# A change to a kernel

A Trainium2 kernel in raw Bass for eight cores. Each change is traced through the code before it is run; then its result is given, and at the end why.

## The inputs

The reference program's inputs, by name, type and shape, before any split over the cores:

~~~text
L0_attn_x: float32 [8, 4096, 1024]
L0_attn_W: float32 [1024, 1024]
L0_attn_b: float32 [1024]
L0_ffn_w1: float32 [4096, 1024]
L0_ffn_b1: float32 [4096]
L0_ffn_w2: float32 [1024, 4096]
L0_ffn_b2: float32 [1024]
L1_attn_Wk: float32 [1024, 1024]
L1_attn_Wv: float32 [1024, 1024]
L1_attn_Wo: float32 [1024, 1024]
L1_attn_freqs: float32 [1024]
L1_ffn_W_in: float32 [2040, 1024]
L1_ffn_b_in: float32 [2040]
L1_ffn_W_out: float32 [1024, 2040]
~~~

## The kernel

This version passes the check below. Parts that the changes do not touch are left out, as marked.

~~~python
import contextlib
import math
import numpy as np
import ml_dtypes
import concourse.bass as bass
import concourse.mybir as mybir
from concourse.bass_utils import run_bass_kernel_spmd
F32 = mybir.dt.float32
BF16 = mybir.dt.bfloat16
I32 = mybir.dt.int32
F8 = mybir.dt.float8e4
AF = mybir.ActivationFunctionType
ALU = mybir.AluOpType
AX = mybir.AxisListType
D = 1024
T = 4096
NKT = 8
NTT = 32
NCH = 8
TREE_DEPTH = 7
TREE_PAR = 8
N_NODES = 255
N_INNER = 127
NTILE = 2 * TREE_PAR
# ... lines 25 to 66 left out
def host_prep(inp):
    f32 = np.float32
    cont = np.ascontiguousarray
    c = {}
# ... lines 71 to 77 stand in the diff
    c["WvT"] = cont(inp["L1_attn_Wv"].astype(f32).T)
    c["WoT"] = cont(inp["L1_attn_Wo"].astype(f32).T)
    c["fr_col"] = cont(inp["L1_attn_freqs"].astype(f32).reshape(8, 128).T)
# ... lines 81 to 99 left out
    per_core = [{"x": cont(inp["L0_attn_x"].astype(f32)[i])} for i in range(8)]
# ... lines 101 to 107 stand in the diff
    "bin_col": ([128, NTILE], F32), "WoutT": ([NTILE * 128, 1024], F32),
    "identf": ([128, 128], F32), "ident": ([128, 128], BF16), "band": ([128, 146], F32),
    "eps_col": ([128, 1], F32),
# ... lines 111 to 113 left out
class Ctx:
# ... lines 115 to 138 stand in the diff
    turned = [(t, True) for t in range(s + 1, NCH)]
    plain = [(t, False) for t in range(s + 1)]
    out = []
    while turned or plain:
        if len(turned) >= len(plain):
            out.append(turned.pop(0))
        else:
            out.append(plain.pop(0))
    return out
FILL = [_fill_order(s) for s in range(NCH)]
def _n_turned(s):
# ... lines 150 to 156 stand in the diff
    def at(name, cols, dtype, off):
        return nc.alloc_sbuf_tensor_at("at_" + name, [128, cols], dtype, offset=base + off)
# ... lines 159 to 162 left out
    xn = at("xn", 2 * D, BF16, 160 * K)
# ... lines 164 to 169 left out
    warm = at("warm", 1, F32, 198 * K + 3872)
    rm = at("rm", 32 * 9, F32, 198 * K)
    nm = at("nm", 32, F32, 198 * K + 1152)
    identf = at("identf", 128, F32, 198 * K + 1280)
    onesf = at("onesf", 128, F32, 198 * K + 1792)
    ident = at("ident", 128, BF16, 198 * K + 2304)
# ... lines 176 to 181 left out
    bcol = at("bcol", 8, F32, 198 * K + 3200)
# ... lines 183 to 189 stand in the diff
    xr = at("xr", 2 * D, F32, 88 * K)
    b2bc = at("b2bc", D, F32, 172 * K)
    zp = at("zp", 1024, F32, 188 * K)
    def sem(name):
        return es.enter_context(nc.semaphore("at_" + name))
    es_ps = contextlib.ExitStack()
# ... lines 196 to 204 left out
    ld_c, ld_id, ld_b2 = sem("ld_c"), sem("ld_id"), sem("ld_b2")
    ld_w = [sem("ld_w%d" % g) for g in range(4)]
    ld_x = [sem("ld_x%d" % b) for b in range(4)]
    st_xT = sem("st_xT")
    st_e = [sem("st_e%d" % b) for b in range(4)]
    ld_e = [sem("ld_e%d" % b) for b in range(3)]
    ld_r = [sem("ld_r%d" % b) for b in range(2)]
    st_o = [sem("st_o%d" % b) for b in range(2)]
    pe_tx, pe_f, pe_tf, pe_e, pe_ct = sem("pe_tx"), sem("pe_f"), sem("pe_tf"), sem("pe_e"), sem("pe_ct")
    pe_mr, pe_t, pe_z, pe_c = sem("pe_mr"), sem("pe_t"), sem("pe_z"), sem("pe_c")
    act_sq, act_fe, act_tf = sem("act_sq"), sem("act_fe"), sem("act_tf")
    act_mr, act_x = sem("act_mr"), sem("act_x")
    dve_st, dve_ag, dve_rs, dve_n, dve_tx = sem("dve_st"), sem("dve_ag"), sem("dve_rs"), sem("dve_n"), sem("dve_tx")
    dve_mx, dve_cm, dve_ct, dve_nm, dve_dg = sem("dve_mx"), sem("dve_cm"), sem("dve_ct"), sem("dve_nm"), sem("dve_dg")
# ... lines 219 to 228 stand in the diff
        return (c0, c1 - c0, c0 - lo) if c1 > c0 else None
# ... lines 230 to 238 left out
    def sync_prog(sync):
# ... lines 240 to 256 left out
        for s in range(NCH):
            for pos, (t, turned) in enumerate(FILL[s]):
                g = 8 * s + pos
                a, b = min(s, t), max(s, t)
                for h in range(2):
                    n = 2 * _sb(a, b) + h
                    sync.wait_ge(st_e[n % 4], 16 * (n // 4 + 1))
                if g < 3:
                    sync.wait_ge(pe_e, 4 * _sb(g, 7) + 4)
# ... lines 266 to 272 stand in the diff
        gpsimd.memset(rm[:], -3.0e38).then_inc(gp_0, 1)
# ... lines 274 to 313 left out
        for q in range(NCH):
            for a in range(q + 1):
                for h in range(2):
# ... lines 317 to 319 left out
                    for m, (r, (c0, w, b0)) in enumerate(todo):
                        o = (n % 4) * 1024 + (r % 2) * 512 + c0
                        ins = gpsimd.tensor_add(out=est[:, o:o + w], in0=est[:, o:o + w], in1=band[:, b0:b0 + w])
                        if m == len(todo) - 1:
                            ins.then_inc(gp_band, 1)
                            n_b += 1
# ... lines 326 to 331 stand in the diff
                                total(0, pos)
# ... lines 333 to 336 left out
        def load_r(i):
            gpsimd.dma_start(out=xr[:, (i % 2) * D:(i % 2 + 1) * D], in_=x_dram[i * 128:(i + 1) * 128, :]).then_inc(ld_r[i % 2], 16)
        def add_b2(i):
            gpsimd.wait_ge(ld_r[i % 2], 16 * (i // 2 + 1))
            r = xr[:, (i % 2) * D:(i % 2 + 1) * D]
            gpsimd.tensor_add(out=r, in0=r, in1=b2bc[:]).then_inc(gp_b, 1)
        def row(i):
            gpsimd.wait_ge(dve_o, i + 1)
            gpsimd.dma_start(out=x1p_dram[i * 128:(i + 1) * 128, :],
                             in_=xr[:, (i % 2) * D:(i % 2 + 1) * D]).then_inc(st_o[i % 2], 16)
# ... lines 347 to 359 stand in the diff
            for r in range(4):
                order.append((8 * (r + 1) + 0.5, 1, r))
                if r:
                    order.append((8 * r + 4.5, 2, r))
# ... lines 364 to 377 stand in the diff
            tensor.wait_ge(dve_n, i + 1)
# ... lines 379 to 514 left out
    def act_prog(scalar):
        def root(pair):
            scalar.wait_ge(dve_ag, 2 * pair + 2)
            if pair >= 2:
                scalar.wait_ge(dve_rs, pair - 1)
            b = pair % 2
            v = st[:, b * 32:(b + 1) * 32].rearrange("p (i c) -> p i c", i=2)[:, :, 13]
            scalar.activation(out=sd[:, 2 * b:2 * b + 2], in_=v, func=AF.Sqrt, bias=epsc[:, 0:1]).then_inc(act_sq, 1)
# ... lines 523 to 534 left out
        def keep_m(s):
            scalar.wait_ge(pe_mr, s + 1)
# ... lines 537 to 542 stand in the diff
            if turned:
                ri = _n_turned(s) + sum(FILL[s][p][1] for p in range(pos))
                scalar.wait_ge(ld_e[g % 3], 16 * (g // 3 + 1))
                scalar.wait_ge(dve_nm, s + 1)
                if ri >= 2:
                    scalar.wait_ge(pe_t, 2 * ri - 2)
                else:
                    scalar.wait_ge(pe_f, 8 * NCH)
                    scalar.wait_ge(st_xT, 16 * NCH)
# ... lines 552 to 575 left out
        for q in range(NCH):
# ... lines 577 to 583 left out
            for a in range(q + 1):
                for r in range(4):
                    n = 4 * a + r
# ... lines 587 to 592 stand in the diff
                        for pos in range(8):
# ... lines 594 to 600 left out
    def dve_prog(vector):
# ... lines 602 to 613 left out
        def normalize(pair):
            b = pair % 2
            vector.wait_ge(act_sq, pair + 1)
            vector.reciprocal(out=rs[:, 2 * b:2 * b + 2], in_=sd[:, 2 * b:2 * b + 2]).then_inc(dve_rs, 1)
            for w in range(2):
                i = 2 * pair + w
                if i >= 4:
                    vector.wait_ge(pe_tx, i - 3)
                vector.wait_ge(dve_rs, pair + 1)
                vector.wait_ge(dve_ag, 2 * pair + 2)
                vector.tensor_scalar(out=xn_of(i), in0=xt[:, (i % 4) * D:(i % 4 + 1) * D],
                                     scalar1=st[:, b * 32 + w * 16 + 12:b * 32 + w * 16 + 13],
                                     scalar2=rs[:, 2 * b + w:2 * b + w + 1],
                                     op0=ALU.subtract, op1=ALU.mult).then_inc(dve_n, 1)
# ... lines 628 to 701 left out
        def inverse(s):
            vector.wait_ge(pe_z, s + 1)
            z = zt[:, (s % 2) * 4:(s % 2 + 1) * 4]
            if s < NCH - 1:
# ... lines 706 to 713 left out
                vector.reciprocal(out=inv[:, (s % 2) * 4:(s % 2 + 1) * 4], in_=z).then_inc(dve_inv, 1)
            else:
                vector.reciprocal(out=inv[:, (s % 2) * 4:(s % 2 + 1) * 4], in_=ptf[1][:, 0:4]).then_inc(dve_inv, 1)
        def rows(i):
            s, r = i // 4, i % 4
            vector.wait_ge(pe_c, i + 1)
            vector.wait_ge(gp_b, i + 1)
            vector.wait_ge(dve_inv, s + 1)
# ... lines 722 to 727 stand in the diff
            else:
                less(s, pos)
        vector.memset(epsc[:], LN_EPS).then_inc(dve_0, 1)
# ... lines 731 to 764 left out
        for s in range(NCH):
# ... lines 766 to 768 left out
            order = [(7.0, 2, 0)]
            for pos in range(8):
# ... lines 771 to 778 stand in the diff
                elif s + 1 < NCH:
# ... lines 780 to 788 stand in the diff
    K = 1024
# ... lines 790 to 814 stand in the diff
                                    ("cprod", 8, F32, 4), ("halfpi", 1, F32, 4), ("small", 40, F32, 4),
                                    ("smalli", 8, I32, 4)):
        at(name, cols, dtype, off)
        off += (cols * size + 31) // 32 * 32
    assert base + off <= nc.sbuf_usable_end - 32
    sems = {}
    for name in ("ld_const", "ld_iota", "ld_wv", "ld_wo", "ld_wout", "ld_win0", "ld_win1", "ld_win2", "ld_win3", "ld_xn0", "ld_xn1",
# ... lines 822 to 828 stand in the diff
    fg, fg_sem = ctx.fg, ctx.fg_sem
    fg_wv, fg_win, fg_wout, fg_wo, fg_xn = fg["wv"], fg["win"], fg["wout"], fg["wo"], fg["xn"]
    cosu, sinu, ang, turn_, turni, iota = fg["cosu"], fg["sinu"], fg["ang"], fg["turn"], fg["turni"], fg["iota"]
    freq, halfpi, rot, small, smalli, fg_ones = fg["freq"], fg["halfpi"], fg["rot"], fg["small"], fg["smalli"], fg["ones"]
    fg_const, fg_iota, fg_t, fg_act, fg_chain = (fg_sem["ld_const"], fg_sem["ld_iota"], fg_sem["dve_t"], fg_sem["act_t"],
                                                 fg_sem["dve_chain"])
# ... lines 835 to 866 stand in the diff
    st_x = [sem("st_x%d" % b) for b in range(4)]
# ... lines 868 to 874 stand in the diff
    xn1_out = xn1_dram.rearrange("p (k t) -> p k t", k=NKT)
    def sync_prog(sync):
        d = ctx.t
        def load_xc(q):
# ... lines 879 to 896 stand in the diff
                sync.wait_ge(dve_t, j + 1)
# ... lines 898 to 902 left out
            if i < NTT:
                if i == 1:
                    sync.dma_start(out=freq[:], in_=d["d_fr_col"]).then_inc(fg_const, 16)
                    sync.dma_start(out=halfpi[:], in_=d["d_halfpi"]).then_inc(fg_const, 16)
# ... lines 907 to 917 stand in the diff
                sync.wait_ge(dve_x, i + 1)
                sync.dma_start(out=x1_dram[i * 128:(i + 1) * 128, :], in_=xo[:, (i % 4) * D:(i % 4 + 1) * D]).then_inc(st_x[i % 4], 16)
                if i == 4 * (NCH - 1):
                    sync.wait_ge(pe_h, NTT * NCH)
                    load_xn1(1)
# ... lines 923 to 939 stand in the diff
# ... lines 940 to 943 left out
        gpsimd.wait_ge(pe_h, NTT * NCH)
        gpsimd.dma_start(out=fg_wout[:].rearrange("p (k n) -> p k n", k=NTILE),
                         in_=d["d_WoutT"].rearrange("(k p) n -> p k n", p=128)).then_inc(fg_sem["ld_wout"], 16)
        gpsimd.wait_ge(pe_o, NTT)
# ... lines 948 to 950 left out
    def pe_prog(tensor):
        def turn(i):
# ... lines 953 to 955 left out
            else:
                tensor.wait_ge(dve_a2, 1)
            dst = pt[i % 2].bitcast(BF16)
            for k in range(NKT):
# ... lines 960 to 1029 stand in the diff
            scalar.wait_ge(dve_b, i + 1)
            scalar.activation(out=c[:, 14:15], in_=c[:, 13:14], func=AF.Sqrt, bias=epsc[:, 0:1]).then_inc(act_q, 1)
        def table(h):
            c = slice(h * 2048, (h + 1) * 2048)
            scalar.wait_ge(fg_t, 1 + h)
            scalar.activation(out=sinu[:, c], in_=ang[:], func=AF.Sin).then_inc(fg_act, 1)
            scalar.wait_ge(fg_act, 3 * h + 1)
            scalar.activation(out=ang[:], in_=ang[:], func=AF.Abs).then_inc(fg_act, 1)
            scalar.wait_ge(fg_act, 3 * h + 2)
            scalar.activation(out=cosu[:, c], in_=ang[:], func=AF.Sin, scale=-1.0, bias=halfpi[:, 0:1]).then_inc(fg_act, 1)
        def table_ends():
            scalar.wait_ge(fg_t, 3)
            scalar.activation(out=rot[:, 8:16], in_=small[:, 0:8], func=AF.Sin).then_inc(fg_act, 1)
            scalar.activation(out=small[:, 8:16], in_=small[:, 0:8], func=AF.Abs).then_inc(fg_act, 1)
# ... lines 1044 to 1088 stand in the diff
            if c == 0:
                vector.tensor_reduce(out=sum2[:], in_=w, op=ALU.add, axis=AX.X, apply_absolute_value=True).then_inc(dve_2, 1)
            else:
                vector.wait_ge(dve_2, c)
                vector.tensor_reduce(out=a2[:], in_=w, op=ALU.add, axis=AX.X, apply_absolute_value=True).then_inc(dve_p, 1)
                vector.wait_ge(dve_p, c)
# ... lines 1095 to 1108 stand in the diff
        ins.then_inc(dve_a2, 1)
        def keep(i):
            vector.wait_ge(pe_t, i + 1)
            if i >= 2:
                vector.wait_ge(st_n[i % 2], 16 * (i // 2))
            vector.tensor_copy(out=xs[:, (i % 2) * D:(i % 2 + 1) * D], in_=pt[i % 2].bitcast(BF16)[:]).then_inc(dve_t, 1)
        def normalize(i):
            x = xo[:, (i % 4) * D:(i % 4 + 1) * D]
            c = st[:, (i % 2) * 16:(i % 2 + 1) * 16]
            vector.wait_ge(act_q, i + 1)
            vector.reciprocal(out=c[:, 15:16], in_=c[:, 14:15]).then_inc(dve_i, 1)
            vector.wait_ge(dve_i, i + 1)
            if i >= 2:
                vector.wait_ge(pe_t, i - 1)
            vector.tensor_scalar(out=xnb[:, (i % 2) * D:(i % 2 + 1) * D], in0=x, scalar1=c[:, 12:13],
                                 scalar2=c[:, 15:16], op0=ALU.subtract, op1=ALU.mult).then_inc(dve_n, 1)
# ... lines 1125 to 1145 left out
        def table(h):
            if h == 0:
                link(vector.memset(fg_ones[:], 1.0))
                vector.wait_ge(fg_const, 16 * 5)
                vector.wait_ge(fg_iota, 16)
            else:
                vector.wait_ge(fg_act, 3 * h)
            for k in range(4):
                link(vector.tensor_scalar(out=ang[:, k * 512:(k + 1) * 512], in0=iota[:],
                                          scalar1=freq[:, 4 * h + k:4 * h + k + 1], scalar2=None, op0=ALU.mult))
            vector.wait_ge(fg_chain, n_t)
            angles(ang[:], turn_[:], turni[:])
        def table_ends():
            link(vector.tensor_scalar(out=small[:, 0:8], in0=freq[:], scalar1=512.0, scalar2=None, op0=ALU.mult))
            vector.wait_ge(fg_chain, n_t)
            angles(small[:, 0:8], small[:, 16:24], smalli[:])
# ... lines 1162 to 1180 stand in the diff
            vector.wait_ge(dve_g, i + 1)
            vector.tensor_add(out=x, in0=po[i % 2][:], in1=x).then_inc(dve_o, 1)
            vector.wait_ge(dve_o, i + 1)
            vector.bn_stats(out=c[:, 0:6], in_=x[:, 0:512])
# ... lines 1185 to 1193 stand in the diff
    ctx.ff = dict(xnb=xnb, xs=xs, pt1=pt[1], ident=ident, st_n=st_n, st_x=st_x, pe_o=pe_o, pe_t=pe_t, dve_o=dve_o, dve_n=dve_n,
                  dve_t=dve_t)
def stage_fg(ctx, xn1_dram, x1_dram, out_dram):
    nc, bl, es = ctx.nc, ctx.block, ctx.es
    fg, fg_sem, ff = ctx.fg, ctx.fg_sem, ctx.ff
    wv, wo, win, wout, xn = fg["wv"], fg["wo"], fg["win"], fg["wout"], fg["xn"]
    cosu, sinu, vv, prod, sums = fg["cosu"], fg["sinu"], fg["vv"], fg["prod"], fg["sums"]
    acts, dec, paths, need, binc = fg["acts"], fg["dec"], fg["paths"], fg["need"], fg["binc"]
    ones, carry, rot, cprod = fg["ones"], fg["carry"], fg["rot"], fg["cprod"]
# ... lines 1203 to 1214 stand in the diff
    ld_xn = [fg_sem["ld_xn%d" % b] for b in range(2)]
    ld_x1 = [sem("ld_x1%d" % b) for b in range(4)]
    st_out = [sem("st_out%d" % b) for b in range(4)]
    pe_l, pe_m, pe_v, pe_o = sem("pe_l"), sem("pe_m"), sem("pe_v"), sem("pe_o")
    act_s, act_v, act_t = sem("act_s"), sem("act_v"), fg_sem["act_t"]
    dve_dec, dve_msk, dve_ev = sem("dve_dec"), sem("dve_msk"), sem("dve_ev")
    dve_p, dve_q, dve_s, dve_m, dve_r = sem("dve_p"), sem("dve_q"), sem("dve_s"), sem("dve_m"), sem("dve_r")
    gp_c, gp_x, gp_0 = sem("gp_c"), sem("gp_x"), sem("gp_0")
# ... lines 1223 to 1289 left out
                    tensor.wait_ge(ff["dve_o"], NTT - 1)
# ... lines 1291 to 1341 left out
                tensor.wait_ge(ff["dve_o"], NTT)
# ... lines 1343 to 1387 left out
    def dve_prog(vector):
# ... lines 1389 to 1448 left out
        for q in range(NCH):
# ... lines 1450 to 1473 left out
            for h in range(4):
                if q + 1 < NCH:
                    rotor(q + 1, h)
                if h:
# ... lines 1478 to 1484 stand in the diff
    "x1p_h": ([T, D], F32),
# ... lines 1486 to 1491 stand in the diff
    es = contextlib.ExitStack()
    with es:
        dram = {}
        for nm in IN_NAMES:
            shape, dt = CONST_SPECS[nm]
            dram["d_" + nm] = nc.dram_tensor(nm, shape, dt, kind="ExternalInput").ap()
        dram["d_x"] = nc.dram_tensor("x", [T, D], F32, kind="ExternalInput").ap()
        for nm, (shape, dt) in HBM_T.items():
            dram["d_" + nm] = nc.dram_tensor(nm, shape, dt, kind="Internal").ap()
        dram["d_out"] = nc.dram_tensor("out", [T, D], F32, kind="ExternalOutput").ap()
# ... lines 1502 to 1511 stand in the diff
def kernel(**inputs):
# ... lines 1513 to 1518 left out
~~~

## The check

Each version is built for the chip and then run in the instruction-level simulator with its race detector on. The run must end, and the outputs must be finite and agree with the reference within bounds. A version can fail by a data race, a semaphore race, a deadlock, NaN or inf, wrong values, a read of memory that it has not written, or a refusal by the build. The simulator fills memory that was never written with NaN and refuses most reads of bytes that still belong to an earlier tile. The race detector takes semaphore waits and drains, with what follows from them, as order. Queue order serves between TensorE's matmuls and transposes, except in the row-tile case below; on another engine it does not order a compute instruction's write after an earlier compute instruction's read, whatever the distance. It also counts as data races, when nothing orders them, two engines on one PSUM bank and 32-partition quadrant, reads included; two matmuls from different row tiles of one tiling mode into one bank and quadrant; and two Pool instructions in which different Q7 cores both read or both write the same 16 partitions, the cores being counted from each operand's start partition. A wait on an engine's compute instruction covers its earlier compute instructions. Most reads of SBUF or PSUM bytes last written under another tensor's name are refused, padding included.

## Change 1, to the kernel above

~~~diff
--- before.py
+++ after.py
@@ -71,7 +71,8 @@
     _ = inp["L1_attn_Wk"]
     c["Wn"] = cont(inp["L0_attn_W"].astype(f32))
     c["b_col"] = cont(inp["L0_attn_b"].astype(f32).reshape(8, 128).T)
-    c["w1T"] = cont(inp["L0_ffn_w1"].astype(f32).T)
+    c["w1T"] = cont(inp["L0_ffn_w1"].astype(f32).reshape(8, 512, 8, 128).transpose(3, 0, 2, 1).reshape(128, 8 * 4096))
+    c["w1N"] = cont(inp["L0_ffn_w1"].astype(f32).reshape(8, 4, 128, 1024).transpose(2, 0, 1, 3).reshape(128, 8 * 4096))
     c["b1_col"] = cont(inp["L0_ffn_b1"].astype(f32).reshape(32, 128).T)
     c["w2T"] = cont(inp["L0_ffn_w2"].astype(f32).T)
     c["b2_row"] = cont(inp["L0_ffn_b2"].astype(f32).reshape(1, 1024))
@@ -101,7 +102,7 @@
     return c, per_core
 CONST_SPECS = {
     "Wn": ([1024, 1024], F32), "b_col": ([128, 8], F32),
-    "w1T": ([1024, 4096], F32), "b1_col": ([128, 32], F32),
+    "w1T": ([128, 8 * 4096], F32), "w1N": ([128, 8 * 4096], F32), "b1_col": ([128, 32], F32),
     "w2T": ([4096, 1024], F32), "b2_row": ([1, 1024], F32),
     "WvT": ([1024, 1024], F32), "WoT": ([1024, 1024], F32),
     "fr_col": ([128, 8], F32), "WinT": ([1024, NTILE * 128], F32),
@@ -115,24 +116,6 @@
     def __init__(self, nc, es, block):
         self.nc, self.es, self.block = nc, es, block
         self.t = {}
-        self.bar = [es.enter_context(nc.semaphore("bar_" + e)) for e in ("sp", "pe", "dve", "act", "pool")]
-        self.bars = 0
-def barrier(ctx):
-    bl = ctx.block
-    ctx.bars += 1
-    n = ctx.bars
-    def meet(me):
-        def prog(eng):
-            eng.nop().then_inc(ctx.bar[me], 1)
-            for other in range(5):
-                if other != me:
-                    eng.wait_ge(ctx.bar[other], n)
-        return prog
-    bl.sync(meet(0))
-    bl.tensor(meet(1))
-    bl.vector(meet(2))
-    bl.scalar(meet(3))
-    bl.gpsimd(meet(4))
 def _sb(a, b):
     return b * (b + 1) // 2 + a
 def _fill_order(s):
@@ -150,7 +133,7 @@
     return sum(NCH - 1 - r for r in range(s))
 def _n_plain(s):
     return sum(r + 1 for r in range(s))
-def stage_attn(ctx, x_dram, xn_dram, e_dram, x1p_dram):
+def stage_attn(ctx, x_dram, xn_dram, e_dram, x1p_dram, s1_dram):
     nc, bl, es = ctx.nc, ctx.block, ctx.es
     base = (nc.sbuf_base + 31) // 32 * 32
     K = 1024
@@ -183,7 +166,12 @@
     epsc = at("epsc", 1, F32, 198 * K + 3232)
     band = at("band", 146, F32, 198 * K + 3264)
     zc = at("zc", 2 * 512, F32, 202 * K)
-    assert base + 206 * K <= nc.sbuf_usable_end - 32
+    a1 = at("a1", NTT, F32, 207 * K + 256)
+    assert base + 207 * K + 768 <= nc.sbuf_usable_end - 32
+    w1s = [at("w1s0", 4096, BF16, 120 * K), at("w1s1", 4096, BF16, 56 * K)]
+    sg = at("sg", 2 * 2048, F8, 202 * K)
+    sg_b = at("sg_b", 2 * 1024, BF16, 202 * K)
+    w1n = at("w1n", 4096, BF16, 176 * K)
     aT = [at("aT0", 8 * 2048, BF16, 128 * K), at("aT1", 8 * 2048, BF16, 96 * K)]
     a16 = at("a16", 2 * 2048, BF16, 164 * K)
     ein = [at("ein%d" % b, 2048, F32, (64 + 8 * b) * K) for b in range(3)]
@@ -219,10 +207,15 @@
     dve_sub, dve_te = sem("dve_sub"), sem("dve_te")
     dve_inv, dve_o, dve_1, dve_0 = sem("dve_inv"), sem("dve_o"), sem("dve_1"), sem("dve_0")
     gp_0, gp_band, gp_b, gp_z, gp_zp = sem("gp_0"), sem("gp_band"), sem("gp_b"), sem("gp_z"), sem("gp_zp")
+    ld_s = [[sem("ld_s%d%d" % (b, p)) for p in range(2)] for b in range(2)]
+    st_s = [sem("st_s%d" % p) for p in range(2)]
+    ld_n, act_s, dve_a, dve_a1 = sem("ld_n"), sem("act_s"), sem("dve_a"), sem("dve_a1")
     N_C = 3
     def xn_of(i):
         return (xn if i % 4 < 2 else xn2)[:, (i % 2) * D:(i % 2 + 1) * D]
     n_half = 2 * _sb(7, 7) + 2
+    def e_half(a, q, r):
+        return 2 * _sb(a, q) + r // 2
     def bands(a, b, r):
         lo = (4 * a + r) * 128 - 9 - 512 * b
         c0, c1 = max(lo, 0), min(lo + 146, 512)
@@ -266,7 +259,6 @@
                 else:
                     sync.wait_ge(act_x, g - 2)
                 sync.dma_start(out=ein[g % 3][:], in_=e_dram[_sb(a, b)]).then_inc(ld_e[g % 3], 16)
-        sync.wait_ge(st_xT, 16 * NCH)
     bl.sync(sync_prog)
     def pool_prog(gpsimd):
         d = ctx.t
@@ -326,6 +318,16 @@
                             gpsimd.wait_ge(gp_band, n_b)
                     gpsimd.dma_start(out=e_dram[_sb(a, q)][:, h * 1024:(h + 1) * 1024],
                                      in_=est[:, (n % 4) * 1024:(n % 4 + 1) * 1024]).then_inc(st_e[n % 4], 16)
+                    for p in range(2):
+                        c = (n - 3 - 3 * p) // 6
+                        if n == 6 * c + 3 + 3 * p and 0 <= c < 8:
+                            if c >= 2:
+                                gpsimd.wait_ge(act_s, 2 * (c - 2) + p + 1)
+                            gpsimd.dma_start(out=w1s[c % 2][:, p * 2048:(p + 1) * 2048],
+                                             in_=d["d_w1T"][:, (2 * c + p) * 2048:(2 * c + p + 1) * 2048]).then_inc(ld_s[c % 2][p], 16)
+                    if q == NCH - 1 and a == 0 and h == 0:
+                        for p in range(2):
+                            gpsimd.wait_ge(st_s[p], 16 * 8)
                     if q == NCH - 1:
                         for pos in range(8):
                             if 2 * a + h == (11 + 3 * pos) // 2 - 2 * (pos == 7) and not FILL[0][pos][1]:
@@ -347,13 +349,17 @@
             if i and i + 1 < NTT:
                 gpsimd.wait_ge(st_o[(i + 1) % 2], 16 * ((i + 1) // 2))
                 load_r(i + 1)
+        def load_n(c):
+            if c:
+                gpsimd.wait_ge(dve_a, 4 * c)
+            gpsimd.dma_start(out=w1n[:], in_=d["d_w1N"][:, c * 4096:(c + 1) * 4096]).then_inc(ld_n, 16)
         load_r(0)
         load_r(1)
         gpsimd.wait_ge(ld_b2, 16)
         add_b2(0)
         add_b2(1)
         for s in range(NCH):
-            order = []
+            order = [(1.0, 3, 0)]
             for pos in range(8):
                 if s + 1 < NCH and not FILL[s + 1][pos][1]:
                     order.append((3 * pos + 7.5, 0, pos))
@@ -364,14 +370,14 @@
                 elif s:
                     order.append((4.5, 2, 0))
             for _, kind, n in sorted(order):
-                if kind == 0:
+                if kind == 3:
+                    load_n(s)
+                elif kind == 0:
                     total(s + 1, n)
                 elif kind == 1:
                     row(4 * s + n)
                 elif 4 * s + n >= 2:
                     add_b2(4 * s + n)
-        for b in range(2):
-            gpsimd.wait_ge(st_o[b], 16 * NTT // 2)
     bl.gpsimd(pool_prog)
     def pe_prog(tensor):
         def turn_x(i):
@@ -537,6 +543,15 @@
             if s >= 2:
                 scalar.wait_ge(dve_sub, _n_plain(s - 1))
             scalar.copy(out=mrow[:, (s % 2) * 512:(s % 2 + 1) * 512], in_=ptf[0][:]).then_inc(act_mr, 1)
+        def sign1(c, p):
+            scalar.wait_ge(ld_s[c % 2][p], 16 * (c // 2 + 1))
+            if c:
+                scalar.wait_ge(st_s[p], 16 * c)
+            scalar.activation(out=sg[:, p * 2048:(p + 1) * 2048], in_=w1s[c % 2][:, p * 2048:(p + 1) * 2048],
+                              func=AF.Sign, saturate=False).then_inc(act_s, 1)
+        def keep_s(c, p):
+            scalar.wait_ge(act_s, 2 * c + p + 1)
+            scalar.dma_start(out=s1_dram[c][:, p * 1024:(p + 1) * 1024], in_=sg_b[:, p * 1024:(p + 1) * 1024]).then_inc(st_s[p], 16)
         def weigh(s, pos):
             g = 8 * s + pos
             t, turned = FILL[s][pos]
@@ -587,6 +602,15 @@
                     copy_e(a, q, r)
                     if n < 4:
                         copy_tf(4 * q + n)
+                    if r % 2 == 1:
+                        at_half = e_half(a, q, r)
+                        for c in range(8):
+                            for p in range(2):
+                                if at_half == 6 * c + 12 + p:
+                                    keep_s(c, p)
+                            for p in range(2):
+                                if at_half == 6 * c + 11 + p:
+                                    sign1(c, p)
                     if q == NCH - 1:
                         if n == 8:
                             keep_m(0)
@@ -722,6 +746,10 @@
             x = xr[:, (i % 2) * D:(i % 2 + 1) * D]
             vector.scalar_tensor_tensor(out=x, in0=pfe[i % 2][:], scalar=inv[:, (s % 2) * 4 + r:(s % 2) * 4 + r + 1],
                                         in1=x, op0=ALU.mult, op1=ALU.add).then_inc(dve_o, 1)
+        def size1(c, jj):
+            vector.wait_ge(ld_n, 16 * (c + 1))
+            vector.tensor_reduce(out=a1[:, 4 * c + jj:4 * c + jj + 1], in_=w1n[:, jj * 1024:(jj + 1) * 1024], op=ALU.add,
+                                 axis=AX.X, apply_absolute_value=True).then_inc(dve_a, 1)
         def item(s, pos):
             if FILL[s][pos][1]:
                 keep_a(s, pos)
@@ -771,8 +799,12 @@
                 order.append((3 * pos + 5.5, 0, pos))
             for r in range(3):
                 order.append((8 * (r + 1) + 0.5, 1, r))
+            for jj in range(4):
+                order.append((3 * jj + 13.0, 3, jj))
             for _, kind, n in sorted(order):
-                if kind == 1:
+                if kind == 3:
+                    size1(s, n)
+                elif kind == 1:
                     rows(4 * s + n)
                 elif kind == 2:
                     inverse(s)
@@ -780,9 +812,14 @@
                     item(s + 1, n)
             if s + 2 < NCH:
                 spread(s + 2)
+            if s == NCH - 1:
+                vector.wait_ge(dve_a, 4 * NCH)
+                vector.tensor_scalar(out=a1[:], in0=a1[:], scalar1=1.0 / D, scalar2=None, op0=ALU.mult).then_inc(dve_a1, 1)
             rows(4 * s + 3)
     bl.vector(dve_prog)
     es_ps.close()
+    ctx.at = dict(a1=a1, warm=warm, epsc=epsc, st_xT=st_xT, st_s=st_s, st_o=st_o, pe_t=pe_t, pe_c=pe_c, pe_mr=pe_mr, act_mr=act_mr,
+                  dve_te=dve_te, dve_ct=dve_ct, dve_inv=dve_inv, dve_o=dve_o, dve_a=dve_a, dve_a1=dve_a1, gp_b=gp_b, gp_z=gp_z)
 def place_fg(ctx):
     nc, es = ctx.nc, ctx.es
     base = (nc.sbuf_base + 31) // 32 * 32
@@ -790,25 +827,25 @@
     t = {}
     def at(name, cols, dtype, off):
         t[name] = nc.alloc_sbuf_tensor_at("fg_" + name, [128, cols], dtype, offset=base + off)
-    at("wout", NTILE * 1024, BF16, 0)
-    at("wo", NKT * 1024, BF16, 32 * K)
-    at("msk", NTILE * 512, BF16, 48 * K)
-    at("win", NKT * NTILE * 128, BF16, 64 * K)
+    at("wout", NTILE * 1024, BF16, 128 * K)
+    at("wo", NKT * 1024, BF16, 64 * K)
+    at("msk", NTILE * 512, BF16, 80 * K)
+    at("win", NKT * NTILE * 128, BF16, 32 * K)
     at("wv", NKT * 1024, BF16, 96 * K)
     at("cosu", NKT * 512, BF16, 112 * K)
     at("sinu", NKT * 512, BF16, 120 * K)
-    at("xn", 2 * NKT * 512, BF16, 128 * K)
-    at("rr", 2 * NKT * 512, BF16, 144 * K)
-    at("vv", NKT * 512, BF16, 160 * K)
-    at("sums", 2 * 1024, F32, 168 * K)
+    at("xn", 2 * NKT * 512, BF16, 160 * K)
+    at("rr", 2 * NKT * 512, BF16, 0)
+    at("vv", NKT * 512, BF16, 16 * K)
+    at("sums", 2 * 1024, F32, 24 * K)
     at("xo", 4 * D, F32, 176 * K)
     at("prod", 2 * 1024, BF16, 192 * K)
     at("acts", 4 * 512, BF16, 196 * K)
     at("dec", 2 * 512, BF16, 200 * K)
-    at("ang", 2048, F32, 64 * K)
-    at("turn", 2048, F32, 72 * K)
-    at("turni", 2048, I32, 80 * K)
-    at("iota", 512, F32, 88 * K)
+    at("ang", 2048, F32, 32 * K)
+    at("turn", 2048, F32, 40 * K)
+    at("turni", 2048, I32, 48 * K)
+    at("iota", 512, F32, 56 * K)
     off = 205 * K + 256
     for name, cols, dtype, size in (("ones", 512, BF16, 2), ("paths", 256, BF16, 2), ("binc", NTILE, F32, 4),
                                     ("carry", 16, F32, 4), ("rot", 16, F32, 4), ("need", 2, F32, 4), ("freq", NKT, F32, 4),
@@ -822,7 +859,7 @@
                  "act_t", "dve_t", "dve_chain"):
         sems[name] = es.enter_context(nc.semaphore("fg_" + name))
     ctx.fg, ctx.fg_sem = t, sems
-def stage_ffn(ctx, xn_dram, x1p_dram, x1_dram, xn1_dram):
+def stage_ffn(ctx, xn_dram, x1p_dram, s1_dram, x1_dram, xn1_dram):
     nc, bl, es = ctx.nc, ctx.block, ctx.es
     base = (nc.sbuf_base + 31) // 32 * 32
     K = 1024
@@ -835,32 +872,35 @@
     fg_ldxn = [fg_sem["ld_xn0"], fg_sem["ld_xn1"]]
     def at(name, cols, dtype, off):
         return nc.alloc_sbuf_tensor_at("ff_" + name, [128, cols], dtype, offset=base + off)
-    sw1 = at("sw1", NKT * T, F8, 0)
-    sw2 = at("sw2", NTT * 1024, F8, 32 * K)
-    wst = at("wst", 4 * 4096, BF16, 64 * K)
-    xc = at("xc", 2 * NKT * 512, BF16, 128 * K)
-    hC = at("hC", NTT * 512, BF16, 144 * K)
+    hCs = [at("hC%d" % b, NTT * 512, BF16, 32 * b * K) for b in range(2)]
+    sw2 = at("sw2", NTT * 1024, F8, 64 * K)
+    wst = at("wst", 4 * 4096, BF16, 96 * K)
+    sw1 = at("sw1", NKT * T, F8, 128 * K)
+    sw1_b = at("sw1_b", NKT * T // 2, BF16, 128 * K)
+    xc = at("xc", 2 * NKT * 512, BF16, 160 * K)
     xo = at("xo", 4 * D, F32, 176 * K)
     a2 = at("a2", D, F32, 192 * K)
     xnb = at("xnb", 2 * D, BF16, 196 * K)
     xs = at("xs", 2 * D, BF16, 200 * K)
-    ident = at("ident", 128, BF16, 204 * K)
-    ones = at("ones", 128, F32, 204 * K + 256)
-    b1 = at("b1", NTT, F32, 204 * K + 768)
-    a1 = at("a1", NTT, F32, 204 * K + 896)
+    ones = at("ones", 128, F32, 204 * K)
+    b1 = at("b1", NTT, F32, 207 * K + 384)
+    ident = at("ident", 128, BF16, 207 * K + 512)
     st = at("st", 2 * 16, F32, 204 * K + 1024)
     epsc = at("epsc", 2, F32, 204 * K + 1152)
-    sum1 = at("sum1", 2 * 512, F32, 200 * K)
     sum2 = at("sum2", D, F32, 196 * K)
-    assert base + 205 * K + 192 <= nc.sbuf_usable_end - 32
+    assert base + 207 * K + 768 <= nc.sbuf_usable_end - 32
+    att = ctx.at
+    a1, at_st_o, at_dve_o = att["a1"], att["st_o"], att["dve_o"]
+    def hC(q):
+        return hCs[q == 1]
     def sem(name):
         return es.enter_context(nc.semaphore("ff_" + name))
     es_ps = contextlib.ExitStack()
+    po = [es_ps.enter_context(nc.psum_tensor("ff_po%d" % b, [128, 1024], F32)) for b in range(2)]
     ph = [es_ps.enter_context(nc.psum_tensor("ff_ph%d" % b, [128, 512], F32)) for b in range(2)]
     pt = [es_ps.enter_context(nc.psum_tensor("ff_pt%d" % b, [128, 512], F32)) for b in range(2)]
-    po = [es_ps.enter_context(nc.psum_tensor("ff_po%d" % b, [128, 1024], F32)) for b in range(2)]
     ld_c = sem("ld_c")
-    ld_w1 = [sem("ld_w1%d" % c) for c in range(8)]
+    ld_s1 = [sem("ld_s1%d" % c) for c in range(8)]
     ld_w2 = [sem("ld_w2%d" % c) for c in range(8)]
     ld_xc = [sem("ld_xc%d" % b) for b in range(2)]
     ld_x = [sem("ld_x%d" % b) for b in range(4)]
@@ -868,7 +908,7 @@
     st_n = [sem("st_n%d" % b) for b in range(2)]
     pe_a, pe_h, pe_o, pe_t = sem("pe_a"), sem("pe_h"), sem("pe_o"), sem("pe_t")
     act_s, act_h = sem("act_s"), sem("act_h")
-    dve_0, dve_1, dve_2, dve_a1, dve_a2 = sem("dve_0"), sem("dve_1"), sem("dve_2"), sem("dve_a1"), sem("dve_a2")
+    dve_0, dve_2, dve_a2 = sem("dve_0"), sem("dve_2"), sem("dve_a2")
     dve_o, dve_x, dve_b, dve_g = sem("dve_o"), sem("dve_x"), sem("dve_b"), sem("dve_g")
     dve_p, dve_i, dve_n, dve_t, act_q = sem("dve_p"), sem("dve_i"), sem("dve_n"), sem("dve_t"), sem("act_q")
     xn_src = xn_dram.rearrange("p (k t) -> p k t", k=NKT)
@@ -879,18 +919,33 @@
             sync.dma_start(out=xc[:, (q % 2) * 4096:(q % 2 + 1) * 4096].rearrange("p (k t) -> p k t", k=NKT),
                            in_=xn_src[:, :, q * 512:(q + 1) * 512]).then_inc(ld_xc[q % 2], 16)
         def load_x(i):
+            sync.wait_ge(at_st_o[i % 2], 16 * (i // 2 + 1))
             sync.dma_start(out=xo[:, (i % 4) * D:(i % 4 + 1) * D], in_=x1p_dram[i * 128:(i + 1) * 128, :]).then_inc(ld_x[i % 4], 16)
         def load_xn1(q):
             for b in range(2):
                 sync.wait_ge(st_n[b], 16 * 2 * (q + 1))
             sync.dma_start(out=fg_xn[:, q * 4096:(q + 1) * 4096].rearrange("p (k t) -> p k t", k=NKT),
                            in_=xn1_out[:, :, q * 512:(q + 1) * 512]).then_inc(fg_ldxn[q], 16)
-        load_xc(0)
         sync.dma_start(out=ident[:], in_=d["d_ident"]).then_inc(ld_c, 16)
         sync.dma_start(out=b1[:], in_=d["d_b1_col"]).then_inc(ld_c, 16)
-        load_xc(1)
+        sync.wait_ge(att["st_xT"], 16 * NCH)
+        sync.wait_ge(att["pe_t"], 2 * _n_turned(NCH))
+        load_xc(0)
+        for p in range(2):
+            sync.wait_ge(att["st_s"][p], 16 * 8)
+        sync.wait_ge(att["pe_c"], 4 * (NCH - 1))
+        for c in range(8):
+            sync.dma_start(out=sw1_b[:, c * 2048:(c + 1) * 2048], in_=s1_dram[c]).then_inc(ld_s1[c], 16)
+        sync.wait_ge(att["dve_a"], 4 * NCH)
+        sync.wait_ge(att["gp_z"], _n_plain(NCH))
         for i in range(4):
             load_x(i)
+        sync.wait_ge(att["gp_b"], NTT)
+        load_xc(1)
+        sync.wait_ge(pe_h, NTT)
+        load_xc(2)
+        sync.wait_ge(pe_h, 2 * NTT)
+        load_xc(3)
         for i in range(NTT + 1):
             if i >= 2:
                 j = i - 2
@@ -907,11 +962,12 @@
                     sync.dma_start(out=fg["binc"][:], in_=d["d_bin_col"]).then_inc(fg_const, 16)
                     sync.dma_start(out=fg["paths"][:], in_=d["d_paths"]).then_inc(fg_const, 16)
                     sync.dma_start(out=fg["need"][:], in_=d["d_need"]).then_inc(fg_const, 16)
-                    sync.wait_ge(act_s, 16)
+                if i == 8:
+                    sync.wait_ge(pe_o, 8)
                     sync.dma_start(out=iota[:], in_=d["d_iota512_row"][0:1, :].partition_broadcast(128)).then_inc(fg_iota, 16)
-                if i % 4 == 0 and 1 <= i // 4 < NCH - 1:
-                    sync.wait_ge(pe_h, NTT * (i // 4))
-                    load_xc(i // 4 + 1)
+                if i % 4 == 0 and 2 <= i // 4 < NCH - 2:
+                    sync.wait_ge(pe_h, NTT * (i // 4 + 1))
+                    load_xc(i // 4 + 2)
                 if i == 4 * (NCH - 1):
                     sync.wait_ge(pe_h, NTT * (NCH - 1))
                     load_xn1(0)
@@ -923,17 +979,15 @@
     bl.sync(sync_prog)
     def pool_prog(gpsimd):
         d = ctx.t
-        for c in range(16):
+        gpsimd.wait_ge(att["pe_c"], NTT)
+        for c in range(8):
             if c >= 4:
-                gpsimd.wait_ge(act_s, c - 3)
-            w = wst[:, (c % 4) * 4096:(c % 4 + 1) * 4096]
-            if c < 8:
-                gpsimd.dma_start(out=w.rearrange("p (k n) -> p k n", k=NKT),
-                                 in_=d["d_w1T"].rearrange("(k p) n -> p k n", p=128)[:, :, c * 512:(c + 1) * 512]).then_inc(ld_w1[c], 16)
-            else:
-                gpsimd.dma_start(out=w.rearrange("p (j n) -> p j n", j=4),
-                                 in_=d["d_w2T"].rearrange("(j p) n -> p j n", p=128)[:, 4 * c - 32:4 * c - 28, :]).then_inc(ld_w2[c - 8], 16)
-        gpsimd.wait_ge(act_s, 16)
+                gpsimd.wait_ge(act_s, 4 * (c - 3))
+                gpsimd.wait_ge(dve_2, c - 3)
+            gpsimd.dma_start(out=wst[:, (c % 4) * 4096:(c % 4 + 1) * 4096].rearrange("p (j n) -> p j n", j=4),
+                             in_=d["d_w2T"].rearrange("(j p) n -> p j n", p=128)[:, 4 * c:4 * c + 4, :]).then_inc(ld_w2[c], 16)
+        gpsimd.wait_ge(act_s, NTT)
+        gpsimd.wait_ge(dve_2, 8)
         gpsimd.dma_start(out=fg_wv[:].rearrange("p (k n) -> p k n", k=NKT),
                          in_=d["d_WvT"].rearrange("(k p) n -> p k n", p=128)).then_inc(fg_sem["ld_wv"], 16)
         gpsimd.wait_ge(fg_act, 9)
@@ -960,70 +1014,78 @@
                 ins = tensor.transpose(dst[:, k * 128:(k + 1) * 128],
                                        xnb[:, (i % 2) * D + k * 128:(i % 2) * D + (k + 1) * 128], ident[:])
             ins.then_inc(pe_t, 1)
-        tensor.wait_ge(dve_0, 1)
-        tensor.wait_ge(ld_c, 32)
-        for q in range(NCH):
+        def layer1(q):
             tensor.wait_ge(ld_xc[q % 2], 16 * (q // 2 + 1))
             for j in range(NTT):
                 r = NTT * q + j
+                c = j // 4
                 if q == 0 and j % 4 == 0:
-                    c = j // 4
-                    tensor.wait_ge(dve_1, c + 1)
-                    if c:
-                        tensor.wait_ge(dve_a1, c)
-                    for b in range(4):
-                        ins = tensor.matmul(pt[0][:, b:b + 1], sum1[:, (c % 2) * 512 + b * 128:(c % 2) * 512 + (b + 1) * 128],
-                                            ones[:, 0:1], start=True, stop=True)
-                    ins.then_inc(pe_a, 1)
-                    tensor.wait_ge(act_s, c + 1)
+                    tensor.wait_ge(ld_s1[c], 16)
                 if r >= 2:
                     tensor.wait_ge(act_h, r - 1)
+                elif r == 0:
+                    tensor.wait_ge(att["dve_te"], 2 * _n_turned(NCH))
+                    tensor.wait_ge(att["dve_ct"], NCH - 1)
                 for k in range(NKT):
-                    ins = tensor.matmul(ph[r % 2][:], sw1[:, k * T + j * 128:k * T + (j + 1) * 128],
+                    o = c * 4096 + k * 512 + (j % 4) * 128
+                    ins = tensor.matmul(ph[r % 2][:], sw1[:, o:o + 128],
                                         xc[:, (q % 2) * 4096 + k * 512:(q % 2) * 4096 + (k + 1) * 512],
                                         start=(k == 0), stop=(k == NKT - 1))
                 ins.then_inc(pe_h, 1)
+        def layer2(q):
             for s in range(4):
                 i = 4 * q + s
                 if i >= 2:
                     tensor.wait_ge(dve_o, i - 1)
+                else:
+                    tensor.wait_ge(at_dve_o, NTT - 1 + i)
+                if i == 0:
+                    tensor.wait_ge(act_s, NTT)
                 for n in range(2):
                     for j in range(NTT):
-                        if s == 0 and n == 0:
-                            if q == 0 and j % 4 == 0:
-                                tensor.wait_ge(act_s, 8 + j // 4 + 1)
-                            if j == 0 or j >= NTT - 2:
-                                tensor.wait_ge(act_h, NTT * q + max(j + 1, NTT - 2))
+                        if s == 0 and n == 0 and (j == 0 or j >= NTT - 2):
+                            tensor.wait_ge(act_h, NTT * q + max(j + 1, NTT - 2))
                         ins = tensor.matmul(po[i % 2][:, n * 512:(n + 1) * 512],
-                                            hC[:, j * 512 + s * 128:j * 512 + (s + 1) * 128],
+                                            hC(q)[:, j * 512 + s * 128:j * 512 + (s + 1) * 128],
                                             sw2[:, j * 1024 + n * 512:j * 1024 + (n + 1) * 512],
                                             start=(j == 0), stop=(j == NTT - 1))
-                    if s == 0 and n == 0 and q:
+                    if s == 0 and n == 0 and q >= 2:
                         turn(i - 1)
                 ins.then_inc(pe_o, 1)
                 if i == 0:
+                    tensor.wait_ge(dve_0, 2)
                     tensor.wait_ge(dve_2, 8)
-                    tensor.wait_ge(dve_a1, 8)
+                    tensor.wait_ge(att["act_mr"], NCH)
+                    tensor.wait_ge(att["dve_inv"], NCH)
                     for n in range(2):
                         ins = tensor.matmul(pt[n][:], ones[:], sum2[:, n * 512:(n + 1) * 512], start=True, stop=True)
                     ins.then_inc(pe_a, 1)
-                if s:
+                if s or q == 1:
                     turn(i - 1)
+        layer1(0)
+        layer1(1)
+        tensor.wait_ge(ld_c, 32)
+        layer2(0)
+        layer2(1)
+        for q in range(2, NCH):
+            layer1(q)
+            layer2(q)
     bl.tensor(pe_prog)
     def act_prog(scalar):
-        def sign1(c):
-            scalar.wait_ge(ld_w1[c], 16)
-            scalar.wait_ge(dve_1, c + 1)
-            scalar.activation(out=sw1[:].rearrange("p (k n) -> p k n", k=NKT)[:, :, c * 512:(c + 1) * 512],
-                              in_=wst[:, (c % 4) * 4096:(c % 4 + 1) * 4096].rearrange("p (k n) -> p k n", k=NKT), func=AF.Sign, saturate=False).then_inc(act_s, 1)
+        def sign2(j):
+            scalar.wait_ge(ld_w2[j // 4], 16)
+            if j == 24:
+                for b in range(2):
+                    scalar.wait_ge(at_st_o[b], 16 * NTT // 2)
+            o = j % 16 * 1024
+            scalar.activation(out=sw2[:, j * 1024:(j + 1) * 1024], in_=wst[:, o:o + 1024], func=AF.Sign,
+                              saturate=False).then_inc(act_s, 1)
         def gelu(q, j):
             r = NTT * q + j
             scalar.wait_ge(pe_h, r + 1)
-            if q == 0 and j % 4 == 0:
-                scalar.wait_ge(dve_a1, j // 4 + 1)
-            if q and j == 0:
+            if q >= 2 and j == 0:
                 scalar.wait_ge(pe_o, 4 * q)
-            scalar.activation(out=hC[:, j * 512:(j + 1) * 512], in_=ph[r % 2][:], func=AF.Gelu,
+            scalar.activation(out=hC(q)[:, j * 512:(j + 1) * 512], in_=ph[r % 2][:], func=AF.Gelu,
                               scale=a1[:, j:j + 1], bias=b1[:, j:j + 1]).then_inc(act_h, 1)
         def root(i):
             c = st[:, (i % 2) * 16:(i % 2 + 1) * 16]
@@ -1044,45 +1106,33 @@
             scalar.wait_ge(fg_act, 8)
             scalar.activation(out=rot[:, 0:8], in_=small[:, 8:16], func=AF.Sin, scale=-1.0,
                               bias=halfpi[:, 0:1]).then_inc(fg_act, 1)
+        scalar.activation(out=att["warm"][:], in_=att["epsc"][:, 0:1], func=AF.Gelu)
         scalar.wait_ge(ld_c, 32)
-        scalar.wait_ge(dve_0, 2)
-        sign1(0)
-        for c in range(8):
-            if c + 1 < 8:
-                sign1(c + 1)
-            for j in range(4):
-                gelu(0, 4 * c + j)
-        for c in range(8):
-            scalar.wait_ge(ld_w2[c], 16)
-            scalar.wait_ge(dve_2, c + 1)
-            scalar.activation(out=sw2[:, c * 4096:(c + 1) * 4096], in_=wst[:, (c % 4) * 4096:(c % 4 + 1) * 4096], func=AF.Sign, saturate=False).then_inc(act_s, 1)
-        for q in range(NCH):
-            if q:
-                for j in range(NTT):
-                    gelu(q, j)
-                root(4 * q - 1)
-            if q == 1:
+        scalar.wait_ge(att["dve_a1"], 1)
+        for r in range(2 * NTT):
+            gelu(r // NTT, r % NTT)
+            for j in range(NTT):
+                if r == 8 + 7 * j // 4:
+                    sign2(j)
+        for i in range(7):
+            if i == 0:
+                scalar.wait_ge(dve_0, 2)
+            root(i)
+        for q in range(2, NCH):
+            for j in range(NTT):
+                gelu(q, j)
+            root(4 * q - 1)
+            if q == 2:
                 scalar.wait_ge(fg_const, 16 * 5)
-            if 1 <= q <= 2:
-                table(q - 1)
-            if q == 2:
+            if q <= 3:
+                table(q - 2)
+            if q == 3:
                 table_ends()
             for s in range(3):
                 root(4 * q + s)
         root(NTT - 1)
     bl.scalar(act_prog)
     def dve_prog(vector):
-        def size1(c):
-            vector.wait_ge(ld_w1[c], 16)
-            if c >= 2:
-                vector.wait_ge(pe_a, c - 1)
-            vector.tensor_reduce(out=sum1[:, (c % 2) * 512:(c % 2 + 1) * 512],
-                                 in_=wst[:, (c % 4) * 4096:(c % 4 + 1) * 4096].rearrange("p (k n) -> p n k", k=NKT),
-                                 op=ALU.add, axis=AX.X, apply_absolute_value=True).then_inc(dve_1, 1)
-        def alpha1(c):
-            vector.wait_ge(pe_a, c + 1)
-            vector.tensor_scalar(out=a1[:, 4 * c:4 * c + 4], in0=pt[0][:, 0:4], scalar1=1.0 / D, scalar2=None,
-                                 op0=ALU.mult).then_inc(dve_a1, 1)
         def size2(c):
             vector.wait_ge(ld_w2[c], 16)
             w = wst[:, (c % 4) * 4096:(c % 4 + 1) * 4096].rearrange("p (j n) -> p n j", j=4)
@@ -1095,14 +1145,9 @@
                 vector.tensor_add(out=sum2[:], in0=sum2[:], in1=a2[:]).then_inc(dve_2, 1)
         vector.memset(ones[:], 1.0).then_inc(dve_0, 1)
         vector.memset(epsc[:], LN_EPS).then_inc(dve_0, 1)
-        size1(0)
-        for c in range(8):
-            if c + 1 < 8:
-                size1(c + 1)
-            alpha1(c)
         for c in range(8):
             size2(c)
-        vector.wait_ge(pe_a, 9)
+        vector.wait_ge(pe_a, 1)
         vector.wait_ge(dve_2, 8)
         for n in range(2):
             ins = vector.tensor_scalar(out=a2[:, n * 512:(n + 1) * 512], in0=pt[n][:], scalar1=1.0 / T, scalar2=None, op0=ALU.mult)
@@ -1162,19 +1207,19 @@
         for i in range(NTT):
             x = xo[:, (i % 4) * D:(i % 4 + 1) * D]
             c = st[:, (i % 2) * 16:(i % 2 + 1) * 16]
-            if i and i % 4 == 0:
-                normalize(i - 1)
-            if i == 4:
+            if i == 8:
                 table(0)
-            elif i == 8:
+            elif i == 12:
                 table(1)
                 table_ends()
+            if i >= 8 and i % 4 == 0:
+                normalize(i - 1)
             vector.wait_ge(pe_o, i + 1)
             if i == 0:
                 vector.wait_ge(dve_a2, 1)
-            if i and i % 4 == 0:
+            if i >= 8 and i % 4 == 0:
                 keep(i - 1)
-            elif i % 4 >= 2:
+            elif i >= 2 and (i < 8 or i % 4 >= 2):
                 keep(i - 2)
             vector.tensor_mul(out=po[i % 2][:], in0=po[i % 2][:], in1=a2[:]).then_inc(dve_g, 1)
             vector.wait_ge(ld_x[i % 4], 16 * (i // 4 + 1))
@@ -1185,9 +1230,9 @@
             vector.bn_stats(out=c[:, 6:12], in_=x[:, 512:1024]).then_inc(dve_x, 1)
             vector.wait_ge(dve_x, i + 1)
             vector.bn_aggr(out=c[:, 12:14], in_=c[:, 0:12]).then_inc(dve_b, 1)
-            if i % 4 != 3 or i == NTT - 1:
+            if i % 4 != 3 or i == 3 or i == NTT - 1:
                 normalize(i)
-            if i % 4 == 3:
+            if i % 4 == 3 and i > 3:
                 keep(i - 1)
     bl.vector(dve_prog)
     es_ps.close()
@@ -1203,12 +1248,12 @@
     msk, rr, xo = fg["msk"], fg["rr"], fg["xo"]
     def sem(name):
         return es.enter_context(nc.semaphore("fg_" + name))
+    ps2 = es.enter_context(nc.psum_tensor("fg_ps2", [128, 512], F32))
+    ps3 = es.enter_context(nc.psum_tensor("fg_ps3", [128, 512], F32))
+    po = es.enter_context(nc.psum_tensor("fg_po", [128, 1024], F32))
     ps0 = es.enter_context(nc.psum_tensor("fg_ps0", [128, 512], F32))
     ps1 = es.enter_context(nc.psum_tensor("fg_ps1", [128, 512], F32))
     pm = es.enter_context(nc.psum_tensor("fg_pm", [128, 1024], F32))
-    ps2 = es.enter_context(nc.psum_tensor("fg_ps2", [128, 512], F32))
-    ps3 = es.enter_context(nc.psum_tensor("fg_ps3", [128, 512], F32))
-    po = es.enter_context(nc.psum_tensor("fg_po", [128, 1024], F32))
     ps = [ps0, ps1, ps2, ps3]
     ld_const, ld_wv, ld_wo, ld_wout = fg_sem["ld_const"], fg_sem["ld_wv"], fg_sem["ld_wo"], fg_sem["ld_wout"]
     ld_win = [fg_sem["ld_win%d" % g] for g in range(4)]
@@ -1478,7 +1523,7 @@
                     evict(4 * q + h - 1)
             evict(4 * q + 3)
     bl.vector(dve_prog)
-IN_NAMES = ["Wn", "w1T", "w2T", "WvT", "WoT", "WinT", "WoutT", "ident", "identf", "eps_col", "b_col", "b1_col", "fr_col",
+IN_NAMES = ["Wn", "w1T", "w1N", "w2T", "WvT", "WoT", "WinT", "WoutT", "ident", "identf", "eps_col", "b_col", "b1_col", "fr_col",
             "band", "b2_row", "iota512_row", "paths", "need", "halfpi", "bin_col"]
 HBM_T = {
     "xnC_h": ([128, NKT * T], BF16),
@@ -1486,6 +1531,7 @@
     "x1_h": ([T, D], F32),
     "xn1C_h": ([128, NKT * T], BF16),
     "e_h": ([36, 128, 2048], F32),
+    "s1_h": ([8, 128, 2048], BF16),
 }
 def build():
     nc = bass.Bass("TRN2", target_bir_lowering=False)
@@ -1502,10 +1548,9 @@
         block = es.enter_context(nc.Block())
         ctx = Ctx(nc, es, block)
         ctx.t.update(dram)
-        stage_attn(ctx, ctx.t["d_x"], ctx.t["d_xnC_h"], ctx.t["d_e_h"], ctx.t["d_x1p_h"])
-        barrier(ctx)
+        stage_attn(ctx, ctx.t["d_x"], ctx.t["d_xnC_h"], ctx.t["d_e_h"], ctx.t["d_x1p_h"], ctx.t["d_s1_h"])
         place_fg(ctx)
-        stage_ffn(ctx, ctx.t["d_xnC_h"], ctx.t["d_x1p_h"], ctx.t["d_x1_h"], ctx.t["d_xn1C_h"])
+        stage_ffn(ctx, ctx.t["d_xnC_h"], ctx.t["d_x1p_h"], ctx.t["d_s1_h"], ctx.t["d_x1_h"], ctx.t["d_xn1C_h"])
         stage_fg(ctx, ctx.t["d_xn1C_h"], ctx.t["d_x1_h"], ctx.t["d_out"])
     return nc
 _BUILT = []
~~~

### Trace

**Step 1. The diff in order.**
- host_prep, CONST_SPECS, IN_NAMES: `w1T` becomes [128, 32768], and `w1N` of the same shape is added.
- `barrier` and its five semaphores go; `stage_attn` and `stage_ffn` gain `s1_dram`.
- New SBUF names: `a1`, `w1s0/1`, `sg` (F8), `sg_b` (BF16, same offset as `sg`), `w1n`.
- New semaphores `ld_s`, `st_s`, `ld_n`, `act_s`, `dve_a`, `dve_a1`.
- Pool: weight loads in the E loop and `load_n`; the closing `st_o` waits go.
- ACT: `sign1`, `keep_s`. DVE: `size1` and the scaling of `a1`.
- place_fg and stage_ffn: new offsets; `sw1` (F8) and `sw1_b` (BF16) share 128K; PSUM order is swapped.
- FFN sync, Pool, PE and ACT: waits on attention semaphores replace the barrier; layer1 runs for two chunks first; w1 signs come from `s1_dram`.

**Step 2. Layout of the weights.** `reshape(8, 512, 8, 128).transpose(3, 0, 2, 1)` gives [p, c, k, n], so chunk c starts at column 4096c. PE reads `o = c * 4096 + k * 512 + (j % 4) * 128`: j=0, k=0 gives 0; j=31, k=7 gives 28672+3584+384 = 32640, and 32640+128 = 32768, the end. `w1N` is [p, c, jj, 1024], and `a1` column 4c+jj is row block j. Both fit their readers.

**Step 3. Can the sign pipeline stall?** Pool issues the load at n = 6c+3+3p: c=0 at 3 and 6, c=7 at 45 and 48. ACT signs at halves 6c+11 and 6c+12, that is 11, 12 up to 53, 54, and stores at 6c+12 and 6c+13, the last at 55. q=7 begins at half 2·28 = 56. For c=2, p=0 (n=15) Pool waits `act_s` 1, produced at half 11, behind n. At half 12 the order is `keep_s(0, 0)` and then `sign1(0, 1)`, so `act_s` rises 1, 2, … in the order the waits assume. No cycle appears in these lines.

**Step 4. Is the staging reused safely?** `sign1(c, p)` waits `st_s[p]` 16c before rewriting its half of `sg`. The next load into `w1s[c % 2]` waits `act_s` 2(c-2)+p+1, the sign that read it. `zc` shares 202K with `sg`; Pool waits both `st_s` at 128 at q=7, a=0, h=0, ahead of the totals. `w1s0` lies in aT1's last 8 KiB, but its last use is half 54, before q=7. What occupies 56K to 64K, and when, stands in lines left out. One DMA at a time is in flight on each `ld_s` and `st_s` semaphore, so no partial counts mix.

**Step 5. Under which names are the `sg` bytes written and read?** The writer is `scalar.activation(out=sg[:, p * 2048:(p + 1) * 2048], ...)`, on tensor `at_sg`: 2048 bytes from 202K + 2048p. The reader is `in_=sg_b[:, p * 1024:(p + 1) * 1024]`, on tensor `at_sg_b`: 1024 BF16, the same 2048 bytes. These are two separate `alloc_sbuf_tensor_at` calls, not one handle viewed through `bitcast`, which the PSUM code does use in `pt[i % 2].bitcast(BF16)`. No printed instruction ever writes `sg_b`. `scalar.wait_ge(act_s, 2 * c + p + 1)` orders the read after the sign, so this is no race; but the bytes were last written under another tensor's name, which the check refuses. It is met at half 12 with c=0, p=0, on every schedule.

**Step 6. Does the same happen later?** Sync writes `sw1_b[:, c * 2048:(c + 1) * 2048]`, bytes 4096c of the region at 128K. PE reads `sw1[:, o:o + 128]` at `layer1(0)`. Nothing writes `sw1` itself any more, since the old `sign1` that did so is removed. This is a second read under a foreign name.

**Step 7. The barrier's replacements for PE and ACT.** `pe_h` follows all attention matmuls, which a wait on PE covers, so `gelu` may write hC at 0 to 64K once they have read. `ph` waits `dve_te` and `dve_ct`; `po` waits `at_dve_o` NTT-1 and NTT; `pt` waits `act_mr` and `dve_inv`. Which PSUM bank each attention tensor holds is not printed, so these closures can only be matched by their names.

**Step 8. The new SBUF handoffs.** `sw2` at 64K to 96K covers `ein` and `xr`: `sign2` waits `ld_w2`, whose DMA came after Pool's `pe_c` 32, and from j=24 (88K) waits all of `st_o`. `wst` at 96K replaces aT1 after `pe_c` 32. `sw1_b` replaces aT0 after `pe_c` 28, whose last reader is s=6. `xc` slot 0 at 160K to 168K waits `st_xT` and all `pe_t`, which retire xn's stores and a16. Slot 1 reaches b2bc at 172K and waits `gp_b` 32. `xo` covers `w1n` and `zp`, waiting `dve_a` 32 and `gp_z`. DVE's `ones` falls in `zc`, but its `rows(31)` waited `pe_c` 32 first.

**Step 9. Does `load_n(0)` overwrite live bytes?** It has no wait for c=0. It follows `gpsimd.wait_ge(ld_b2, 16)`, but the tenant of 176K to 184K and Pool's waits before that load are left out. From c=1 it waits `dve_a` 4c, all four readers of the previous chunk. The first load stays open and carries no weight.

**Step 10. x1p through HBM.** `load_x(i)` waits `at_st_o[i % 2]` 16·(i//2+1). For i=0 that is 16, for i=31 it is 256. Pool waits `st_o` before it reloads a slot, so one store per semaphore is outstanding. That read is ordered.

**Step 11. Space and operands.** fg's tail runs from 205K+256 = 210176 bytes, plus 1024+512+64+64+64+32+32+32+32+160+32 = 2048, to 212224. `a1` starts there, at 207K+256, and ends at 212352; `b1` ends at 212480; `ident` ends at 212736. The new assert needs base + 212736, 512 bytes above fg's. Base and `sbuf_usable_end` are not printed, so the sum cannot be finished. By the Trainium skill's DMA page a casting DMA must come from GpSimd, and `w1T` and `w1N` to BF16 do; ACT's store is BF16 to BF16, which is legal there.

**Step 12. Weighing.** The handoffs that replace the barrier hold where their lines are printed. The read of `sg_b` is certain and comes early in attention; `sw1` repeats it in the FFN. Unseen placements (176K, 56K) and the 512 bytes of space are only possible faults. The forecast is a refused read at `keep_s(0, 0)`: bytes still belonging to `sg`, read as `sg_b`.

Verdict before the run: it reads memory that it has not written, or goes out of bounds (chance of passing: 14 in 100).

### Result

The version read memory that it had not written, or went out of bounds.

~~~text
RuntimeError: Attempt to read data for sbuf tensor at_sg_b_75 (id: 37) accessed memory that's potentially conflicting with
  - at_sg_74 (line 141, 
~~~

## Trying a fix

Step 5 found this: the message's at_sg_b_75 (id: 37) is its sg_b, and the owner, at_sg_74, is its sg; the message is cut after "line 141,". Step 6's sw1/sw1_b pair needs the same cure. Each pair must share one allocation, with a bitcast view.

~~~diff
--- before.py
+++ after.py
@@ -170,6 +170,6 @@
     assert base + 207 * K + 768 <= nc.sbuf_usable_end - 32
     w1s = [at("w1s0", 4096, BF16, 120 * K), at("w1s1", 4096, BF16, 56 * K)]
-    sg = at("sg", 2 * 2048, F8, 202 * K)
     sg_b = at("sg_b", 2 * 1024, BF16, 202 * K)
+    sg = sg_b.bitcast(F8)
     w1n = at("w1n", 4096, BF16, 176 * K)
     aT = [at("aT0", 8 * 2048, BF16, 128 * K), at("aT1", 8 * 2048, BF16, 96 * K)]
@@ -876,6 +876,6 @@
     sw2 = at("sw2", NTT * 1024, F8, 64 * K)
     wst = at("wst", 4 * 4096, BF16, 96 * K)
-    sw1 = at("sw1", NKT * T, F8, 128 * K)
     sw1_b = at("sw1_b", NKT * T // 2, BF16, 128 * K)
+    sw1 = sw1_b.bitcast(F8)
     xc = at("xc", 2 * NKT * 512, BF16, 160 * K)
     xo = at("xo", 4 * D, F32, 176 * K)
~~~

Both sides of each pair now name one allocation. The kernel already writes and reads PSUM through separate bitcast calls on one handle, from a wider to a narrower type, so a view should keep the tensor's identity. Sizes, offsets and waits stay the same. The risks are that an SBUF handle lacks this bitcast for F8, and that a race in the many handoffs replacing the barrier was hidden by the early stop. A pass is somewhat more likely than not. Chance of passing: 66 in 100.

The patched version passed the check.

The pass confirms that BF16 allocations with `bitcast(F8)` views are accepted in SBUF and that nothing hidden behind the first refusal fails the check; it was not run on a chip. The patch only quiets the check: bytes, offsets and waits are as before, and no part of the change is given up. Both pairs were mended together, so no run shows that `sw1` alone would have been refused.

## Why change 1 failed

The deciding rule is the check's own: most reads of SBUF or PSUM bytes last written under another tensor's name are refused, this store's source read among them, however well semaphores order them. Before the change no such pair stood on these lines: the FFN's old `sign1` wrote `sw1` by name, and PE read it by that name.

The addresses, byte counts and waits are equal before and after the patch. On a chip the store would read the same bytes that `sign1` wrote, the sign's completion having been awaited: only the checker objects (not run on a chip).

The trace in hindsight. The forecast was right, by the right cause. Step 5 decided it. Step 6 named a second pair, `sw1_b` against `sw1`, which the first refusal kept from being reached; in the patched version each pair is one allocation with a bitcast view.

One detail of Step 4 is false: `w1s0` holds only the even chunks, so its last use is `sign1(6, 1)` at half 6·6+12 = 48; half 54 is the last use of `w1s1`. Both come before q=7, so the conclusion drawn there stands.

Steps 4, 7, 9 and 11 left doubts on unprinted lines: 56K, the PSUM banks, `load_n(0)` and the space limit. The patched version keeps those placements and waits unchanged, and neither the build nor the simulator objected to them.

To carry over. When two tensors lie over the same bytes, whatever their dtypes, check that each read uses the tensor through which those bytes were last written, or a view (`bitcast`) of the same allocation, not a second allocation over them: under this check, ordering by semaphore does not make the second name readable.
